# A change to a kernel

A Trainium2 kernel in raw Bass. Each change is traced through the code before it is run; then its result is given, and at the end why.

## The inputs

The reference program's inputs, by name, type and shape:

~~~text
L0_attn_hidden_states: float32 [4, 1024, 256]
L0_attn_Wq: float32 [256, 256]
L0_attn_bq: float32 [256]
L0_attn_Wk: float32 [256, 256]
L0_attn_bk: float32 [256]
L0_attn_Wv: float32 [256, 256]
L0_attn_bv: float32 [256]
L0_attn_Wo: float32 [256, 256]
L0_attn_bo: float32 [256]
L0_attn_emb_rel_k: float32 [1, 9, 16]
L0_attn_emb_rel_v: float32 [1, 9, 16]
L0_ffn_gate_w: float32 [256, 8]
L0_ffn_gate_b: float32 [8]
L0_ffn_w1: float32 [8, 256, 1024]
L0_ffn_w3: float32 [8, 256, 1024]
L0_ffn_w2: float32 [8, 1024, 256]
~~~

## The kernel

This version passes the check below. Parts that the changes do not touch are left out, as marked.

~~~python
import concourse.bass as bass
from concourse import mybir
from contextlib import ExitStack
F32 = mybir.dt.float32
BF16 = mybir.dt.bfloat16
ALU = mybir.AluOpType
ACT = mybir.ActivationFunctionType
AX = mybir.AxisListType
P = 128
NB, L, E = 4, 1024, 256
H, D = 16, 16
T = NB * L
NT = T // P
TB = L // P
KC = E // P
CH = 512
NC = T // CH
CT = CH // P
W = 4
NM = 2 * W + 1
# ... lines 21 to 25 left out
BW = P + 2 * W
X = 8
F = 1024
FC = F // P
TS = 2 * P
NS = 2 * T // TS + X - 1
N_ZERO = NS * TS // P // 6
FAR = -1e30
# ... lines 34 to 36 left out
def after(eng, sem, value):
    if not (isinstance(value, int) and value <= 0):
        eng.wait_ge(sem, value)
def scratch(nc):
    def dram(name, shape, dt):
        return nc.dram_tensor(name, shape, dt, kind="Internal").ap()
    return dict(
        xn=dram("xn_rows", [T, E], F32),
        q=dram("q_rows", [T, E], F32),
        k=dram("k_rows", [W + T + W, E], F32),
        v=dram("v_rows", [W + T + W, E], F32),
        vx=dram("vx_rows", [T, H * VW], F32),
        sq=dram("q_stack", [NB, H // HG, HG, ROWS, L], BF16),
        sk=dram("k_stack", [NB, H // HG, HG, ROWS, L], BF16),
# ... lines 51 to 57 stand in the diff
        def ps(name, shape, dt=F32):
            return ctx.enter_context(nc.psum_tensor("a_" + name, shape, dt))
        def sem(name):
            return ctx.enter_context(nc.semaphore("a_" + name))
# ... lines 62 to 66 left out
        relk = sb("relk", [P, NM])
        hmask = sb("hmask", [P, 8])
        rk = sb("rk", [P, NM, 8])
# ... lines 70 to 72 left out
        mv = sb("mv", [P, 3, CT])
        std = sb("std", [P, CT])
        rstd = sb("rstd", [P, CT])
        xn = sb("xn", [P, CT, E])
# ... lines 77 to 82 stand in the diff
        qrow = sb("qrow", [P, CT, E])
        krow = sb("krow", [P, CT, E])
        pT = ps("pT", [P, 2, CH])
        pqk = ps("pqk", [P, 2 * KC, CH])
        pv = ps("pv", [P, 2, CH])
        w_in, const_ok, x_in = sem("w_in"), sem("const_ok"), sem("x_in")
        dchain, var_ok, std_ok, xn_ok = sem("dchain"), sem("var_ok"), sem("std_ok"), sem("xn_ok")
        tp_ok, xnT_ok, qk_ok, v_ok, qkT_ok = sem("tp_ok"), sem("xnT_ok"), sem("qk_ok"), sem("v_ok"), sem("qkT_ok")
        rows_ok, rel_ok, qrow_ok, krow_ok = sem("rows_ok"), sem("rel_ok"), sem("qrow_ok"), sem("krow_ok")
        v_out, rel_out, rest_ok, bias_ok = sem("v_out"), sem("rel_out"), sem("rest_ok"), sem("bias_ok")
        part_ok = [sem(f"part_ok{i}") for i in range(3)]
        st_xn, st_rows, st_v, st_pad = sem("st_xn"), sem("st_rows"), sem("st_v"), sem("st_pad")
        st_part = [sem(f"st_part{i}") for i in range(3)]
# ... lines 96 to 99 left out
        RELW = NM * H
# ... lines 101 to 109 left out
        with nc.Block() as block:
            @block.sync
            def _(sp):
                sp.dma_start(xt[:], x_v[0]).then_inc(x_in, 16)
                for n, src in (("q", Wq), ("k", Wk), ("v", Wv)):
                    sp.dma_start(w[n][:], src.rearrange("(k p) e -> p k e", p=P)).then_inc(w_in, 16)
# ... lines 116 to 118 left out
                sp.dma_start(bvb[:], bv.rearrange("(o e) -> o e", o=1).broadcast_to([P, E])).then_inc(w_in, 16)
# ... lines 120 to 122 left out
                sp.dma_start(gw[:], gate_w.rearrange("(k p) e -> p k e", p=P)).then_inc(w_in, 16)
                sp.dma_start(gb[:], gate_b.rearrange("(o e) -> o e", o=1).broadcast_to([P, X])).then_inc(w_in, 16)
# ... lines 125 to 128 left out
                def put_xn(n):
                    sp.wait_ge(xn_ok, n + 1)
                    sp.dma_start(rows_view(dr["xn"])[n], xn[:]).then_inc(st_xn, 16)
                    if not isinstance(n, int) or n + 1 < NC:
                        sp.dma_start(xt[:], x_v[n + 1]).then_inc(x_in, 16)
                def put_part(n, b, u, p):
                    sp.wait_ge(part_ok[p], n + 1)
                    for a, (stack, (j0, j1, step)) in enumerate(((dr["sq"], Q_PLACES[p]), (dr["sk"], K_PLACES[p]))):
                        count = len(range(j0, j1, step))
                        for k in range(KC):
                            rows = stack[b, 2 * k:2 * k + 2, :, :, u * CH:(u + 1) * CH].rearrange(
                                "g h (d j) c -> (g h d) j c", j=6)
                            src = part[p][:, a * KC + k, :].rearrange("p (o c) -> p o c", o=1)
# ... lines 142 to 165 left out
            def _(pool):
                nc.gpsimd.memset(zpad[:], 0.0).then_inc(const_ok, 1)
                nc.gpsimd.memset(vx[:], 0.0).then_inc(const_ok, 1)
                pool.wait_ge(const_ok, 2)
                nc.gpsimd.memset(vx[:, :, :, D:D + 1], 1.0).then_inc(const_ok, 1)
                nc.gpsimd.memset(hmask[:], 1.0).then_inc(const_ok, 1)
                pool.wait_ge(const_ok, 4)
                nc.gpsimd.affine_select(out=hmask[:], in_=hmask[:], compare_op=ALU.is_ge, fill=0.0, base=0,
                                        pattern=[[-D, 8]], channel_multiplier=1).then_inc(const_ok, 1)
                pool.wait_ge(const_ok, 5)
                nc.gpsimd.affine_select(out=hmask[:], in_=hmask[:], compare_op=ALU.is_ge, fill=0.0, base=D - 1,
                                        pattern=[[D, 8]], channel_multiplier=-1).then_inc(const_ok, 1)
                pool.wait_ge(const_ok, 6)
                pool.wait_ge(w_in, 16 * N_LOAD)
                nc.gpsimd.tensor_tensor(rk[:], relk[:].rearrange("p (m o) -> p m o", o=1).broadcast_to([P, NM, 8]),
                                        hmask[:].rearrange("p (o h) -> p o h", o=1).broadcast_to([P, NM, 8]),
                                        ALU.mult).then_inc(const_ok, 1)
# ... lines 183 to 249 left out
            def _(act):
# ... lines 251 to 258 left out
                def chunk(n, u, b):
# ... lines 260 to 287 left out
                    nc.scalar.copy(part[1][:], rest[:]).then_inc(part_ok[1], 1)
                root(0)
                act.wait_ge(w_in, 16 * N_LOAD)
                nc.scalar.mul(bcol[:, 0, :], bcol[:, 0, :], float(D) ** -0.5).then_inc(bias_ok, 1)
# ... lines 292 to 295 left out
            def _(pe):
# ... lines 297 to 303 left out
                def chunk(n, u, b):
# ... lines 305 to 330 left out
                    for i in range(CT):
                        for k in range(KC):
                            o = (i % 2) * RG + k * NM * 8
                            last = nc.tensor.matmul(pv[:, i // 2, o:o + NM * 8], qkT[:, k, i * P:(i + 1) * P],
# ... lines 335 to 338 left out
                                                    start=(k == 0), stop=(k == KC - 1))
                    last.then_inc(rel_ok, 1)
                columns(0)
# ... lines 342 to 348 stand in the diff
    QUOTA = 52
    B1, B2, BP = 3, 3, 3
    with ExitStack() as ctx:
        def sb(name, shape, dt=F32):
            return ctx.enter_context(nc.sbuf_tensor("t_" + name, shape, dt))
        def ps(name, shape, dt=F32):
            return ctx.enter_context(nc.psum_tensor("t_" + name, shape, dt))
        def sem(name):
            return ctx.enter_context(nc.semaphore("t_" + name))
        def sems(name):
            return [sem(f"{name}{i}") for i in range(2)]
# ... lines 360 to 363 left out
        vx = sb("vx", [P, 2, TB, HG * VW])
        pr = sb("pr", [P, BP, HG, CH])
        mx = sb("mx", [P, HG, TB, 2])
        ma = sb("ma", [P, HG, TB])
        mb = sb("mb", [P, HG, TB])
# ... lines 369 to 380 stand in the diff
        s2 = ps("s2", [P, B2, CH])
        po = ps("po", [P, CH])
        misc = ps("misc", [P, CH])
        in1, in2, vin, ones_ok = sems("in1_"), sems("in2_"), sems("vin"), sem("ones_ok")
        zeros_ok = sem("zeros_ok")
        s1_ok, mx_ok, chain, mparts_ok, mt_ps_ok, mt_ok, m_in = (
            sem("s1_ok"), sem("mx_ok"), sem("chain"), sem("mparts_ok"), sem("mt_ps_ok"), sem("mt_ok"), sem("m_in"))
        s2_ok, exp_ok, pv_ok, ot_ok, otT_ok, oa_ok = (
            sem("s2_ok"), sem("exp_ok"), sem("pv_ok"), sem("ot_ok"), sem("otT_ok"), sem("oa_ok"))
        sq = dr["sq"].rearrange("b g h r c -> (b g) r h c")
        sk = dr["sk"].rearrange("b g h r c -> (b g) r h c")
        vd = dr["vx"].rearrange("(b i p) (g v) -> b g p i v", p=P, i=TB, v=HG * VW)
# ... lines 393 to 399 left out
        def load_window(eng, t, u, came):
            eng.dma_start(qw[:, u, :], q_v[t]).then_inc(came[u], 16)
            eng.dma_start(kw[:, u, :], bass.AP(k_v[t].tensor, k_v[t].offset, [[E, P], [1, NM * E]])).then_inc(came[u], 16)
        q_v = dr["q"].rearrange("(n p) e -> n p e", p=P)
        k_v = dr["k"][0:T, :].rearrange("(n p) e -> n p e", p=P)
        with nc.Block() as block:
            @block.sync
            def _(sp):
                def load1(g, u):
                    for dst, src in ((q1, sq), (k1, sk)):
                        sp.dma_start(dst[0:ROWS, u], src[g]).then_inc(in1[u], 16)
                def load2(g, b, gg, u):
                    for dst, src in ((q2, sq), (k2, sk)):
                        sp.dma_start(dst[0:ROWS, u], src[g]).then_inc(in2[u], 16)
                    sp.dma_start(vx[:, u], vd[b, gg]).then_inc(vin[u], 16)
                def maximum(g, u):
                    sp.wait_ge(mt_ok, g + 1)
# ... lines 417 to 433 stand in the diff
                    if more1:
                        sp.wait_ge(s1_ok, XS * (g + 2))
                        load1(g + 3, 1 - u)
                    maximum(g + 1, 1 - u)
                    if more2:
                        sp.wait_ge(pv_ok, 2 * TB * (g + 1))
# ... lines 440 to 442 left out
                step(0, 0, 2, 0)
                step(1, 0, 3, 1)
                with sp.Fori(0, NB - 2) as r:
                    for v in range(4):
                        step(4 * r + 2 + v, r + 1, v, v % 2)
                step(10, 3, 0, 0)
                step(11, 3, 1, 1)
                step(12, 3, 2, 0)
                step(13, 3, 3, 1, more1=False)
                step(14, 0, 0, 0, more1=False, more2=False)
            @block.gpsimd
            def _(pool):
# ... lines 455 to 468 stand in the diff
                        load_window(pool, t + 2, u, win_in)
                def load_rows(m):
                    after(pool, sent[m % 2], 2 * CT * 16 * (m // 2))
                    pool.dma_start(xn[:, m % 2], xn_v[m]).then_inc(xn_in[m % 2], 16)
                def send(t):
# ... lines 474 to 488 stand in the diff
                        for r in range((t - TB) * NT // (NT - TB), (t - TB + 1) * NT // (NT - TB)):
                            send(r)
                for u in range(2):
                    pool.wait_ge(sent[u], 16 * NT)
            @block.tensor
            def _(pe):
                def pass1(g, u, n):
                    h, i, half, bank = n // (2 * TB), n // 2 % TB, n % 2, turn(u, n, XS)
# ... lines 497 to 570 left out
                values(NG - 1, 1, 2 * TB - 1)
                output_rows(NG - 1, 1, NG)
            @block.vector
            def _(dve):
                CHAIN = 4
# ... lines 576 to 588 stand in the diff
                        scores = band[:, t, :, :].rearrange("p m h -> p (m h)")
                        nc.vector.tensor_tensor(scores, scores, dot[:], ALU.add).then_inc(band_ok, 1)
                    else:
                        dve.wait_ge(band_ok, t + 1)
                        nc.vector.tensor_reduce(bmax[:, t, :], band[:, t, :, :].rearrange("p m h -> p h m"),
                                                AX.X, ALU.max).then_inc(bmax_ok, 1)
                def maxima(b, v):
                    def link(ins, k):
                        ins.then_inc(chain, 1)
                        dve.wait_ge(chain, g * CHAIN + k)
                    g, u = NG // NB * b + v, v % 2
# ... lines 600 to 608 stand in the diff
                    dve.wait_ge(mx_ok, (g + 1) * XS)
                    link(nc.vector.tensor_tensor(ma[:], mx[:, :, :, 0], mx[:, :, :, 1], ALU.max), 1)
                    dve.wait_ge(bmax_ok, TB * (b + 1))
                    link(nc.vector.tensor_tensor(mb[:], ma[:], bmax_v[:, b, v], ALU.max), 2)
                    link(nc.vector.tensor_scalar(mparts[:, 0], mb[:], -1.0, None, ALU.mult), 3)
                    link(nc.vector.scalar_tensor_tensor(out=mparts[:, 1], in0=mb[:], scalar=-1.0, in1=mparts[:, 0],
                                                        op0=ALU.mult, op1=ALU.subtract), 4)
# ... lines 616 to 625 stand in the diff
                    maxima(0, v)
                with dve.Fori(1, NB - 1) as b:
                    for v in range(NG // NB):
# ... lines 629 to 631 left out
            @block.scalar
            def _(act):
                def copy_sums(g, half):
                    act.wait_ge(pv_ok, 2 * TB * g + TB * (half + 1))
                    after(act, otT_ok, 2 * g + half)
                    nc.scalar.copy(ot[:], po[:]).then_inc(ot_ok, 1)
                oa_v = oa[:].rearrange("p (b s i) (g h) v -> p b s g i h v", i=CT, s=2, h=HG)
                def keep_rows(b, v, half):
                    act.wait_ge(otT_ok, 2 * (NG // NB * b + v) + half + 1)
                    nc.scalar.copy(oa_v[:, b, half, v],
                                   misc[:].rearrange("p (i h v) -> p i h v", h=HG, v=VW)[:, :, :, 0:D + 1]).then_inc(oa_ok, 1)
                def keep_maximum(g):
                    act.wait_ge(mt_ps_ok, g + 1)
                    after(act, m_in, 16 * MROWS * g)
                    nc.scalar.copy(mt[:], misc[0:2 * HG * TB, 0:P // 2].bitcast(BF16)).then_inc(mt_ok, 1)
                def exps(b, v, before=None):
                    g, u = NG // NB * b + v, v % 2
                    for n in range(XS):
# ... lines 650 to 653 left out
                        nc.scalar.activation(pr[:, turn(u, k, 2 * TB), n % HG], s2[:, turn(u, n, XS)], ACT.Exp).then_inc(exp_ok, 1)
# ... lines 655 to 671 left out
                    for v in range(1, final + 1):
                        exps(b, v, (b, v - 1))
                for v in range(final + 1):
# ... lines 675 to 808 stand in the diff
            return ctx.enter_context(nc.sbuf_tensor("e_" + name, shape, dt))
        def ps(name, shape, dt=F32):
            return ctx.enter_context(nc.psum_tensor("e_" + name, shape, dt))
        def sem(name):
            return ctx.enter_context(nc.semaphore("e_" + name))
        def sems(name):
            return [sem(f"{name}{i}") for i in range(2)]
        ST = TS // P
# ... lines 817 to 823 left out
        sg = sb("sg", [P, 2, TS])
# ... lines 825 to 828 left out
        py = ps("py", [P, ST, CH])
        w_in, x_in, y_out = sems("w_in"), sems("x_in"), sems("y_out")
        xt_ps, xt_ok, a_ok, g_ok, h_ok, y_ps, y_ok = (
            sem("xt_ps"), sem("xt_ok"), sem("a_ok"), sem("g_ok"), sem("h_ok"), sem("y_ps"), sem("y_ok"))
        xs = dr["xs"].rearrange("(s i p) e -> s p i e", p=P, i=ST)
# ... lines 834 to 841 left out
        pick = sb("pick", [P, H, M0])
# ... lines 843 to 849 left out
        prod = sb("prod", [P, 2, NM, E])
# ... lines 851 to 862 left out
        c_in, set_ok, v_in = sem("c_in"), sem("set_ok"), sems("v_in")
        bs_ok, e_ok, prod_ok, et_ps_ok, et_ok, rv_ok = (
            sem("bs_ok"), sem("e_ok"), sem("prod_ok"), sem("et_ps_ok"), sem("et_ok"), sem("rv_ok"))
        chain, on_ok, on_ps_ok, ont_ok, att_ok, res_ok = (
            sem("chain"), sem("on_ok"), sem("on_ps_ok"), sem("ont_ok"), sem("att_ok"), sem("res_ok"))
# ... lines 868 to 872 left out
        def slots(eng, body):
# ... lines 874 to 892 left out
        with nc.Block() as block:
            @block.sync
            def _(sp):
                def load(s, u):
                    ex = sp.value_load(table[0:1, bass.ds(s, 1)], min_val=0, max_val=X - 1)
                    sp.dma_start(xr[:, u], xs[s]).then_inc(x_in[u], 16)
                    sp.dma_start(w1s[:, u], w1[ex].rearrange("(k p) f -> p k f", p=P)).then_inc(w_in[u], 16)
                    sp.dma_start(w3s[:, u], w3[ex].rearrange("(k p) f -> p k f", p=P)).then_inc(w_in[u], 16)
                    sp.dma_start(w2s[:, u], w2[ex].rearrange("(k p) f -> p k f", p=P)).then_inc(w_in[u], 16)
                def load_tile(t, u):
                    sp.dma_start(vs[:, u].rearrange("p m e -> p (m e)"), windows(t)).then_inc(v_in[u], 16)
                    sp.dma_start(xt[:, u, :], x_v[t]).then_inc(v_in[u], 16)
                def slot(s, u, k, tiles=True):
                    if not isinstance(s, int) or 0 < s < NS - 1:
                        sp.wait_ge(y_ps, s)
                        load(s + 1, 1 - u)
                    if tiles and not (isinstance(s, int) and s >= TSLOTS - 1):
                        for i in range(2):
                            sp.wait_ge(prod_ok, 2 * s + i + 1)
                            load_tile(2 * s + 2 + i, i)
                load(0, 0)
                load_tile(0, 0)
                load_tile(1, 1)
                sp.dma_start(wo[:], Wo.rearrange("(k p) e -> p k e", p=P)).then_inc(c_in, 16)
                sp.dma_start(bob[:], bo.rearrange("(o e) -> o e", o=1).broadcast_to([P, E])).then_inc(c_in, 16)
                for m in range(NM):
                    r = m % M0 * H
                    sp.dma_start(rv[r:r + H, m // M0, :], rel_v[0, m:m + 1, :].broadcast_to([H, D])).then_inc(c_in, 16)
                load(1, 1)
                slots(sp, slot)
# ... lines 923 to 1130 left out
def combine(nc, c, dr, dst, gates, res, out):
    I32 = mybir.dt.int32
    with ExitStack() as ctx:
        def sb(name, shape, dt=F32):
            return ctx.enter_context(nc.sbuf_tensor("c_" + name, shape, dt))
        def sem(name):
            return ctx.enter_context(nc.semaphore("c_" + name))
# ... lines 1138 to 1144 left out
        with nc.Block() as block:
            @block.gpsimd
            def _(pool):
                for t in range(NT):
                    u = t % BUF
                    after(pool, o_ok, t - BUF + 1)
                    for k in range(2):
                        nc.gpsimd.indirect_dma_start(
                            out=y[:, u, k, :], out_offset=None, in_=dr["ys"],
                            in_offset=bass.IndirectOffsetOnAxis(ap=dst[:, t, k:k + 1], axis=0)).then_inc(y_in[u], 16)
            @block.vector
            def _(dve):
                with dve.Fori(0, NT // BUF) as r:
                    for u in range(BUF):
                        t = BUF * r + u
                        dve.wait_ge(y_in[u], 32 * r + 32)
                        dve.wait_ge(o_out[u], 16 * r)
                        nc.vector.scalar_tensor_tensor(out=half[:, u, :], in0=y[:, u, 0, :], scalar=gates[:, t, 0:1],
                                                       in1=res[:, t, :], op0=ALU.mult, op1=ALU.add).then_inc(part_ok, 1)
                        dve.wait_ge(part_ok, t + 1)
                        nc.vector.scalar_tensor_tensor(out=o[:, u, :], in0=y[:, u, 1, :], scalar=gates[:, t, 1:2],
                                                       in1=half[:, u, :], op0=ALU.mult, op1=ALU.add).then_inc(o_ok, 1)
            @block.sync
            def _(sp):
                with sp.Fori(0, NT // BUF) as r:
                    for u in range(BUF):
                        t = BUF * r + u
                        sp.wait_ge(o_ok, t + 1)
                        sp.dma_start(out_v[t], o[:, u, :]).then_inc(o_out[u], 16)
                for u in range(BUF):
                    sp.wait_ge(o_out[u], 16 * NT // BUF)
def constants(nc, c):
    with ExitStack() as ctx:
        made = ctx.enter_context(nc.semaphore("const_made"))
        with nc.Block() as block:
            @block.gpsimd
            def _(pool):
                count = [0]
                def then(ins):
                    count[0] += 1
                    ins.then_inc(made, 1)
                    pool.wait_ge(made, count[0])
                for m in (c["ident"], c["ident16"]):
                    then(nc.gpsimd.memset(m[:], 0.0))
                    then(nc.gpsimd.affine_select(out=m[:], in_=m[:], compare_op=ALU.not_equal, fill=1.0, base=0,
                                                 pattern=[[-1, P]], channel_multiplier=1))
                then(nc.gpsimd.memset(c["far"][:], FAR))
                then(nc.gpsimd.affine_select(out=c["far"][:], in_=c["far"][:], compare_op=ALU.is_ge, fill=0.0, base=0,
                                             pattern=[[1, BW]], channel_multiplier=-1))
                then(nc.gpsimd.affine_select(out=c["far"][:], in_=c["far"][:], compare_op=ALU.is_ge, fill=0.0, base=2 * W,
                                             pattern=[[-1, BW]], channel_multiplier=1))
                then(nc.gpsimd.memset(c["edge"][:], 0.0))
                first = c["edge"][:].rearrange("p (b i) m -> p b i m", i=TB)[:, :, 0, :]
                final = c["edge"][:].rearrange("p (b i) m -> p b i m", i=TB)[:, :, TB - 1, :]
                then(nc.gpsimd.affine_select(out=first, in_=first, compare_op=ALU.is_ge, fill=FAR, base=-W,
                                             pattern=[[0, NB], [1, NM]], channel_multiplier=1))
                then(nc.gpsimd.affine_select(out=final, in_=final, compare_op=ALU.is_ge, fill=FAR, base=P - 1 + W,
                                             pattern=[[0, NB], [-1, NM]], channel_multiplier=-1))
def build(nc, x, Wq, bq, Wk, bk, Wv, bv, Wo, bo, rel_k, rel_v, gate_w, gate_b, w1, w3, w2, out, stages=9):
    with ExitStack() as ctx:
        def sb(name, shape, dt=F32):
            return ctx.enter_context(nc.sbuf_tensor(name, shape, dt))
        c = dict(ident=sb("ident", [P, P]), ident16=sb("ident16", [P, P], BF16), far=sb("far", [P, BW], BF16),
                 edge=sb("edge", [P, NT, NM]))
# ... lines 1209 to 1211 left out
        dr = scratch(nc)
        band = sb("band", [P, NT, NM, H])
        neg = sb("neg", [P, NT, H])
        oa = sb("oa", [P, NT, H, D + 1])
        dst = sb("dst", [P, NT, 2], mybir.dt.int32)
        gates = sb("gates", [P, NT, 2])
        table = sb("table", [1, NS], mybir.dt.int32)
        constants(nc, c)
        with ExitStack() as early:
# ... lines 1221 to 1233 stand in the diff
_INS = ['L0_attn_hidden_states', 'L0_attn_Wq', 'L0_attn_bq', 'L0_attn_Wk', 'L0_attn_bk', 'L0_attn_Wv', 'L0_attn_bv',
        'L0_attn_Wo', 'L0_attn_bo', 'L0_attn_emb_rel_k', 'L0_attn_emb_rel_v', 'L0_ffn_gate_w', 'L0_ffn_gate_b',
        'L0_ffn_w1', 'L0_ffn_w3', 'L0_ffn_w2']
# ... lines 1237 to 1250 left out
~~~

## The check

Each version is built for the chip and then run in the instruction-level simulator with its race detector on. The run must end, and the outputs must be finite and agree with the reference within bounds. A version can fail by a data race, a semaphore race, a deadlock, NaN or inf, wrong values, a read of memory that it has not written, or a refusal by the build. The simulator fills memory that was never written with NaN and refuses most reads of bytes that still belong to an earlier tile.

## Change 1, to the kernel above

~~~diff
--- before.py
+++ after.py
@@ -51,7 +51,7 @@
         xs=dram("slot_rows", [NS * TS, E], F32),
         ys=dram("slot_outputs", [NS * TS, E], F32),
     )
-def norm_and_project(nc, c, dr, x, Wq, bq, Wk, bk, Wv, bv, rel_k, gate_w, gate_b, band, logits):
+def norm_and_project(nc, c, dr, x, Wq, bq, Wk, bk, Wv, bv, rel_k, gate_w, gate_b, band, dst, gates, table):
     with ExitStack() as ctx:
         def sb(name, shape, dt=F32):
             return ctx.enter_context(nc.sbuf_tensor("a_" + name, shape, dt))
@@ -77,6 +77,7 @@
         xnT = sb("xnT", [P, 2, KC, CH])
         qkT = sb("qkT", [P, 2 * KC, CH])
         rest = sb("rest", [P, 2 * KC, CH])
+        logits = sb("logits", [P, NT, X])
         part = [sb(f"part{i}", [P, 2 * KC, CH], BF16) for i in range(3)]
         vrow = sb("vrow", [P, CT, E])
         vx = sb("vx", [P, CT, H, VW])
@@ -342,7 +343,8 @@
                 pe.wait_ge(w_in, 16 * N_LOAD)
                 pe.wait_ge(const_ok, 7)
                 chunks(pe, chunk)
-def attention(nc, c, dr, band, bmax, neg, oa, dst, zero):
+            route(nc, block, ctx, logits, rel_out, pT, dst, gates, table)
+def attention(nc, c, dr, band, bmax, neg, oa, dst):
     XS = 2 * TB * HG
     PIECES = 3
     MLEAD = 9
@@ -369,12 +371,13 @@
         mparts = sb("mparts", [P, 4, HG, TB], BF16)
         mt = sb("mt", [2 * HG * TB, P], BF16)
         ot = sb("ot", [P, CH])
+        zero = sb("zero", [P, 1, E])
         xn = sb("xn", [P, 2, CT, E])
         qw = sb("qw", [P, 2, E])
         kw = sb("kw", [P, 2, NM * E])
-        prod = sb("prod", [P, NM, H * D])
+        prod = sb("prod", [P, 2, NM, H * D])
         dot = sb("dot", [P, NM * H])
-        xn_in, sent, zero_out = sems("xn_in"), sems("sent"), sem("zero_out")
+        xn_in, sent, zero_ok, zero_out = sems("xn_in"), sems("sent"), sem("zero_ok"), sem("zero_out")
         win_early, win_in = sems("win_early"), sems("win_in")
         mul_ok, sum_ok, band_ok, bmax_ok = sem("mul_ok"), sem("sum_ok"), sem("band_ok"), sem("bmax_ok")
         s1 = ps("s1", [P, B1, CH])
@@ -417,17 +420,18 @@
                     for j in range(MROWS):
                         sp.dma_start(q2[ROWS + j:ROWS + j + 1, u].rearrange("o h (i t) -> o (h i) t", t=P),
                                      mt[j * HG * TB:(j + 1) * HG * TB, :]).then_inc(m_in, 16)
-                zeros = dr["xs"].rearrange("(z p r) e -> z p (r e)", p=P, r=6)
+                zeros = dr["xs"].rearrange("(z p r) e -> z p r e", p=P, r=6)
                 load1(0, 0)
                 load_window(sp, 0, 0, win_early)
                 load_window(sp, 1, 1, win_early)
                 load2(0, 0, 0, 0)
                 load1(1, 1)
+                sp.wait_ge(zero_ok, 1)
                 for t in range(2, TB + 2):
                     sp.wait_ge(mul_ok, t - 1)
                     load_window(sp, t, t % 2, win_early)
                     for z in range((t - 2) * N_ZERO // TB, (t - 1) * N_ZERO // TB):
-                        sp.dma_start(zeros[z], zero[:]).then_inc(zero_out, 16)
+                        sp.dma_start(zeros[z], zero[:].broadcast_to([P, 6, E])).then_inc(zero_out, 16)
                 maximum(0, 0)
                 load2(1, 0, 1, 1)
                 def step(g, b2, g2, u, more1=True, more2=True):
@@ -455,14 +459,15 @@
                 for u in range(2):
                     nc.gpsimd.memset(k2[ROWS:ROWS + MROWS, u], 1.0).then_inc(ones_ok, 1)
                 pool.wait_ge(ones_ok, 2)
+                nc.gpsimd.memset(zero[:], 0.0).then_inc(zero_ok, 1)
                 xn_v = dr["xn"].rearrange("(c i p) e -> c p i e", p=P, i=CT)
                 def window_products(t, u, k, more=True):
                     if t < TB + 2:
                         pool.wait_ge(win_early[u], 32 * (k + 1))
                     else:
                         pool.wait_ge(win_in[u], 32 * (k + 1 - (TB + 2) // 2))
-                    after(pool, sum_ok, PIECES * t)
-                    nc.gpsimd.tensor_tensor(prod[:], kw[:, u, :].rearrange("p (m e) -> p m e", m=NM),
+                    after(pool, sum_ok, PIECES * (t - 1))
+                    nc.gpsimd.tensor_tensor(prod[:, u], kw[:, u, :].rearrange("p (m e) -> p m e", m=NM),
                                             qw[:, u:u + 1, :].broadcast_to([P, NM, E]), ALU.mult).then_inc(mul_ok, 1)
                     if more:
                         pool.wait_ge(mul_ok, t + 1)
@@ -474,15 +479,16 @@
                     m = t // CT
                     if t == 0:
                         pool.wait_ge(zero_out, 16 * N_ZERO)
-                        load_rows(0)
                     if t % CT == 0:
-                        if m + 1 < NC:
+                        if 1 < m + 1 < NC:
                             load_rows(m + 1)
                         pool.wait_ge(xn_in[m % 2], 16 * (m // 2 + 1))
                     for k in range(2):
                         nc.gpsimd.indirect_dma_start(
                             out=dr["xs"], out_offset=bass.IndirectOffsetOnAxis(ap=dst[:, t, k:k + 1], axis=0),
                             in_=xn[:, m % 2, t % CT, :], in_offset=None).then_inc(sent[m % 2], 16)
+                load_rows(0)
+                load_rows(1)
                 for t in range(NT):
                     window_products(t, t % 2, t // 2, more=TB <= t < NT - 2)
                     if t >= TB:
@@ -576,13 +582,13 @@
                 bmax_v = bmax[:].rearrange("p (b i) (g h) -> p b g h i", i=TB, h=HG)
                 neg_v = neg[:].rearrange("p (b i) (g h) -> p b g h i", i=TB, h=HG)
                 first = [2, 3, 4, 6, 7]
-                def window(t, piece):
+                def window(t, u, piece):
                     M = NM // PIECES
                     if piece < PIECES:
                         dve.wait_ge(mul_ok, t + 1)
                         nc.vector.tensor_reduce(
                             dot[:, piece * M * H:(piece + 1) * M * H],
-                            prod[:, piece * M:(piece + 1) * M, :].rearrange("p m (h d) -> p (m h) d", d=D),
+                            prod[:, u, piece * M:(piece + 1) * M, :].rearrange("p m (h d) -> p (m h) d", d=D),
                             AX.X, ALU.add).then_inc(sum_ok, 1)
                     elif piece == PIECES:
                         dve.wait_ge(sum_ok, PIECES * (t + 1))
@@ -600,9 +606,9 @@
                     g0, more = isinstance(b, int) and g == 0, not isinstance(b, int) or b < NB - 1
                     for n in range(XS):
                         if g0 and n % 8 in first:
-                            window(n // 8, first.index(n % 8))
+                            window(n // 8, n // 8 % 2, first.index(n % 8))
                         elif more and n // 4 in range(4, 4 + PIECES + 2) and n % 4 == 0 and not g0:
-                            window(TB * (b + 1) + 2 * v, n // 4 - 4)
+                            window(TB * (b + 1) + 2 * v, 0, n // 4 - 4)
                         dve.wait_ge(s1_ok, g * XS + n + 1)
                         nc.vector.reduce_max(mx[:, n // (2 * TB), n // 2 % TB, n % 2:n % 2 + 1],
                                              s1[:, turn(u, n, XS), :], AX.X).then_inc(mx_ok, 1)
@@ -616,10 +622,10 @@
                     nc.vector.tensor_tensor(neg_v[:, b, v], mparts[:, 0], mparts[:, 1], ALU.add).then_inc(mparts_ok, 1)
                     if g0:
                         for piece in range(PIECES + 2):
-                            window(TB, piece)
+                            window(TB, 0, piece)
                     if more:
                         for piece in range(PIECES + 2):
-                            window(TB * (b + 1) + 2 * v + 1, piece)
+                            window(TB * (b + 1) + 2 * v + 1, 1, piece)
                 nc.vector.memset(mparts[:], 0.0).then_inc(zeros_ok, 1)
                 dve.wait_ge(zeros_ok, 1)
                 for v in range(NG // NB):
@@ -675,134 +681,130 @@
                     exps(NB - 1, v, (NB - 1, v - 1) if v else (NB - 2, final))
                 copy_sums(NG - 1, 1)
                 keep_rows(NB - 1, final, 1)
-def route(nc, c, logits, dst, gates, table, zero):
+def route(nc, block, ctx, logits, logits_ok, psum, dst, gates, table):
     I32 = mybir.dt.int32
-    with ExitStack() as ctx:
-        def sb(name, shape, dt=F32):
-            return ctx.enter_context(nc.sbuf_tensor("r_" + name, shape, dt))
-        def sem(name):
-            return ctx.enter_context(nc.semaphore("r_" + name))
-        KMAX = T // TS
-        iota_e = sb("iota_e", [P, X])
-        iota_k = sb("iota_k", [P, KMAX])
-        iota_s = sb("iota_s", [1, NS])
-        iota_i = sb("iota_i", [P, NS], I32)
-        tri = sb("tri", [P, P], BF16)
-        ones = sb("ones", [P, P], BF16)
-        m = sb("m", [P, 2, NT])
-        eq = sb("eq", [P, NT, X])
-        cand = sb("cand", [P, NT, X])
-        first = sb("first", [P, 2, NT])
-        hot = sb("hot", [P, 2, NT, X])
-        rest = sb("rest", [P, NT, X])
-        gap = sb("gap", [P, NT])
-        eg = sb("eg", [P, NT])
-        sg = sb("sg", [P, NT])
-        chosen = sb("chosen", [P, NT, X], BF16)
-        total = sb("total", [P, NT, X])
-        scan = sb("scan", [P, 2, NT, X])
-        over = sb("over", [P, X, KMAX])
-        slots = sb("slots", [P, X])
-        ends = sb("ends", [P, 2, X])
-        start = sb("start", [P, X])
-        place = sb("place", [P, NT, X])
-        pick = sb("pick", [P, 2, NT, X])
-        where = sb("where", [P, 2, NT])
-        past = sb("past", [1, NS, X])
-        tab = sb("tab", [1, NS])
-        pc = ctx.enter_context(nc.psum_tensor("r_pc", [P, NT * X], F32))
-        pt = ctx.enter_context(nc.psum_tensor("r_pt", [P, NT * X], F32))
-        made, chain, gap_ok, eg_ok, chosen_ok, count_ok, dst_ok = (
-            sem("made"), sem("chain"), sem("gap_ok"), sem("eg_ok"), sem("chosen_ok"), sem("count_ok"), sem("dst_ok"))
-        CONST = 7
-        def over_x(a):
-            return a.rearrange("p (n o) -> p n o", o=1).broadcast_to([P, NT, X])
-        def over_n(a):
-            return a.rearrange("p (o e) -> p o e", o=1).broadcast_to([P, NT, X])
-        with nc.Block() as block:
-            @block.gpsimd
-            def _(pool):
-                count = [0]
-                def then(ins):
-                    count[0] += 1
-                    ins.then_inc(made, 1)
-                    pool.wait_ge(made, count[0])
-                then(nc.gpsimd.iota(iota_i[:], [[1, NS]], base=0, channel_multiplier=0))
-                nc.gpsimd.memset(tri[:], 1.0).then_inc(made, 1)
-                nc.gpsimd.memset(ones[:], 1.0).then_inc(made, 1)
-                count[0] += 2
-                then(nc.gpsimd.memset(zero[:], 0.0))
-                then(nc.gpsimd.affine_select(out=tri[:], in_=tri[:], compare_op=ALU.is_gt, fill=0.0, base=0,
-                                             pattern=[[1, P]], channel_multiplier=-1))
-                then(nc.gpsimd.tensor_copy(iota_s[:], iota_i[0:1, :]))
-                then(nc.gpsimd.tensor_copy(iota_e[:], iota_i[:, 0:X]))
-            @block.vector
-            def _(dve):
-                count = [0]
-                def then(ins):
-                    count[0] += 1
-                    ins.then_inc(chain, 1)
-                    dve.wait_ge(chain, count[0])
-                dve.wait_ge(made, CONST)
-                then(nc.vector.tensor_scalar(iota_k[:], iota_i[:, 0:KMAX], float(TS), None, ALU.mult))
-                for k, src in ((0, logits), (1, rest)):
-                    then(nc.vector.tensor_reduce(m[:, k, :], src[:], AX.X, ALU.max))
-                    then(nc.vector.tensor_tensor(eq[:], src[:], over_x(m[:, k, :]), ALU.is_equal))
-                    then(nc.vector.scalar_tensor_tensor(out=cand[:], in0=eq[:], scalar=-float(X), in1=over_n(iota_e[:]),
-                                                        op0=ALU.mult, op1=ALU.add))
-                    then(nc.vector.tensor_reduce(first[:, k, :], cand[:], AX.X, ALU.min))
-                    then(nc.vector.tensor_scalar_add(first[:, k, :], first[:, k, :], float(X)))
-                    then(nc.vector.tensor_tensor(hot[:, k], over_n(iota_e[:]), over_x(first[:, k, :]), ALU.is_equal))
-                    if k == 0:
-                        then(nc.vector.scalar_tensor_tensor(out=rest[:], in0=hot[:, 0], scalar=FAR, in1=logits[:],
-                                                            op0=ALU.mult, op1=ALU.add))
-                nc.vector.tensor_tensor(chosen[:], hot[:, 0], hot[:, 1], ALU.add).then_inc(chosen_ok, 1)
-                nc.vector.tensor_tensor(gap[:], m[:, 1, :], m[:, 0, :], ALU.subtract).then_inc(gap_ok, 1)
-                dve.wait_ge(eg_ok, 1)
-                then(nc.vector.tensor_scalar_add(sg[:], eg[:], 1.0))
-                then(nc.vector.reciprocal(gates[:, :, 0], sg[:]))
-                then(nc.vector.tensor_tensor(gates[:, :, 1], eg[:], gates[:, :, 0], ALU.mult))
-                dve.wait_ge(count_ok, 1)
-                nc.vector.tensor_copy(total[:], pt[:].rearrange("p (n e) -> p n e", e=X))
-                then(nc.vector.tensor_copy(scan[:, 0], pt[:].rearrange("p (n e) -> p n e", e=X)))
-                a, step = 0, 1
-                while step < NT:
-                    then(nc.vector.tensor_copy(scan[:, 1 - a, 0:step, :], scan[:, a, 0:step, :]))
-                    then(nc.vector.tensor_tensor(scan[:, 1 - a, step:, :], scan[:, a, step:, :], scan[:, a, 0:NT - step, :], ALU.add))
-                    a, step = 1 - a, 2 * step
-                then(nc.vector.tensor_tensor(over[:], scan[:, a, NT - 1, :].rearrange("p (e o) -> p e o", o=1).broadcast_to([P, X, KMAX]),
-                                             iota_k[:].rearrange("p (o k) -> p o k", o=1).broadcast_to([P, X, KMAX]), ALU.is_gt))
-                then(nc.vector.tensor_reduce(slots[:], over[:], AX.X, ALU.add))
-                then(nc.vector.tensor_copy(ends[:, 0, :], slots[:]))
-                b, step = 0, 1
-                while step < X:
-                    then(nc.vector.tensor_copy(ends[:, 1 - b, 0:step], ends[:, b, 0:step]))
-                    then(nc.vector.tensor_tensor(ends[:, 1 - b, step:], ends[:, b, step:], ends[:, b, 0:X - step], ALU.add))
-                    b, step = 1 - b, 2 * step
-                then(nc.vector.tensor_tensor(start[:], ends[:, b, :], slots[:], ALU.subtract))
-                then(nc.vector.tensor_scalar(start[:], start[:], float(TS), None, ALU.mult))
-                then(nc.vector.tensor_tensor(place[:], scan[:, a], total[:], ALU.subtract))
-                then(nc.vector.tensor_tensor(place[:], place[:], pc[:].rearrange("p (n e) -> p n e", e=X), ALU.add))
-                then(nc.vector.tensor_tensor(place[:], place[:], over_n(start[:]), ALU.add))
-                for k in range(2):
-                    then(nc.vector.tensor_tensor(pick[:, k], hot[:, k], place[:], ALU.mult))
-                    then(nc.vector.tensor_reduce(where[:, k, :], pick[:, k], AX.X, ALU.add))
-                then(nc.vector.tensor_tensor(past[:], iota_s[:].rearrange("p (s o) -> p s o", o=1).broadcast_to([1, NS, X]),
-                                             ends[0:1, b, :].rearrange("p (o e) -> p o e", o=1).broadcast_to([1, NS, X]), ALU.is_ge))
-                then(nc.vector.tensor_reduce(tab[:], past[:], AX.X, ALU.add))
-                then(nc.vector.tensor_scalar_min(tab[:], tab[:], float(X - 1)))
-                then(nc.vector.tensor_copy(table[:], tab[:]))
-                nc.vector.tensor_copy(dst[:], where[:].rearrange("p k n -> p n k")).then_inc(dst_ok, 1)
-            @block.scalar
-            def _(act):
-                act.wait_ge(gap_ok, 1)
-                nc.scalar.activation(eg[:], gap[:], ACT.Exp).then_inc(eg_ok, 1)
-            @block.tensor
-            def _(pe):
-                pe.wait_ge(made, CONST)
-                pe.wait_ge(chosen_ok, 1)
-                nc.tensor.matmul(pc[:], tri[:], chosen[:].rearrange("p n e -> p (n e)"), start=True, stop=True)
-                nc.tensor.matmul(pt[:], ones[:], chosen[:].rearrange("p n e -> p (n e)"), start=True, stop=True).then_inc(count_ok, 1)
+    def sb(name, shape, dt=F32):
+        return ctx.enter_context(nc.sbuf_tensor("r_" + name, shape, dt))
+    def sem(name):
+        return ctx.enter_context(nc.semaphore("r_" + name))
+    KMAX = T // TS
+    iota_e = sb("iota_e", [P, X])
+    iota_k = sb("iota_k", [P, KMAX])
+    iota_s = sb("iota_s", [1, NS])
+    iota_i = sb("iota_i", [P, NS], I32)
+    tri = sb("tri", [P, P], BF16)
+    ones = sb("ones", [P, P], BF16)
+    m = sb("m", [P, 2, NT])
+    eq = sb("eq", [P, NT, X])
+    cand = sb("cand", [P, NT, X])
+    first = sb("first", [P, 2, NT])
+    hot = sb("hot", [P, 2, NT, X])
+    rest = sb("rest", [P, NT, X])
+    gap = sb("gap", [P, NT])
+    eg = sb("eg", [P, NT])
+    sg = sb("sg", [P, NT])
+    chosen = sb("chosen", [P, NT, X], BF16)
+    total = sb("total", [P, NT, X])
+    scan = sb("scan", [P, 2, NT, X])
+    over = sb("over", [P, X, KMAX])
+    slots = sb("slots", [P, X])
+    ends = sb("ends", [P, 2, X])
+    start = sb("start", [P, X])
+    place = sb("place", [P, NT, X])
+    pick = sb("pick", [P, 2, NT, X])
+    where = sb("where", [P, 2, NT])
+    past = sb("past", [1, NS, X])
+    tab = sb("tab", [1, NS])
+    pc, pt = psum[:, 0, 0:NT * X], psum[:, 1, 0:NT * X]
+    made, chain, gap_ok, eg_ok, chosen_ok, count_ok, dst_ok = (
+        sem("made"), sem("chain"), sem("gap_ok"), sem("eg_ok"), sem("chosen_ok"), sem("count_ok"), sem("dst_ok"))
+    CONST = 6
+    def over_x(a):
+        return a.rearrange("p (n o) -> p n o", o=1).broadcast_to([P, NT, X])
+    def over_n(a):
+        return a.rearrange("p (o e) -> p o e", o=1).broadcast_to([P, NT, X])
+    @block.gpsimd
+    def _(pool):
+        count = [0]
+        def then(ins):
+            count[0] += 1
+            ins.then_inc(made, 1)
+            pool.wait_ge(made, count[0])
+        then(nc.gpsimd.iota(iota_i[:], [[1, NS]], base=0, channel_multiplier=0))
+        then(nc.gpsimd.memset(tri[:], 1.0))
+        then(nc.gpsimd.memset(ones[:], 1.0))
+        then(nc.gpsimd.affine_select(out=tri[:], in_=tri[:], compare_op=ALU.is_gt, fill=0.0, base=0,
+                                     pattern=[[1, P]], channel_multiplier=-1))
+        then(nc.gpsimd.tensor_copy(iota_s[:], iota_i[0:1, :]))
+        then(nc.gpsimd.tensor_copy(iota_e[:], iota_i[:, 0:X]))
+    @block.vector
+    def _(dve):
+        count = [0]
+        def then(ins):
+            count[0] += 1
+            ins.then_inc(chain, 1)
+            dve.wait_ge(chain, count[0])
+        dve.wait_ge(made, CONST)
+        dve.wait_ge(logits_ok, NC)
+        then(nc.vector.tensor_scalar(iota_k[:], iota_i[:, 0:KMAX], float(TS), None, ALU.mult))
+        for k, src in ((0, logits), (1, rest)):
+            then(nc.vector.tensor_reduce(m[:, k, :], src[:], AX.X, ALU.max))
+            then(nc.vector.tensor_tensor(eq[:], src[:], over_x(m[:, k, :]), ALU.is_equal))
+            then(nc.vector.scalar_tensor_tensor(out=cand[:], in0=eq[:], scalar=-float(X), in1=over_n(iota_e[:]),
+                                                op0=ALU.mult, op1=ALU.add))
+            then(nc.vector.tensor_reduce(first[:, k, :], cand[:], AX.X, ALU.min))
+            then(nc.vector.tensor_scalar_add(first[:, k, :], first[:, k, :], float(X)))
+            then(nc.vector.tensor_tensor(hot[:, k], over_n(iota_e[:]), over_x(first[:, k, :]), ALU.is_equal))
+            if k == 0:
+                then(nc.vector.scalar_tensor_tensor(out=rest[:], in0=hot[:, 0], scalar=FAR, in1=logits[:],
+                                                    op0=ALU.mult, op1=ALU.add))
+        nc.vector.tensor_tensor(chosen[:], hot[:, 0], hot[:, 1], ALU.add).then_inc(chosen_ok, 1)
+        nc.vector.tensor_tensor(gap[:], m[:, 1, :], m[:, 0, :], ALU.subtract).then_inc(gap_ok, 1)
+        dve.wait_ge(eg_ok, 1)
+        then(nc.vector.tensor_scalar_add(sg[:], eg[:], 1.0))
+        then(nc.vector.reciprocal(gates[:, :, 0], sg[:]))
+        then(nc.vector.tensor_tensor(gates[:, :, 1], eg[:], gates[:, :, 0], ALU.mult))
+        dve.wait_ge(count_ok, 1)
+        nc.vector.tensor_copy(total[:], pt.rearrange("p (n e) -> p n e", e=X))
+        then(nc.vector.tensor_copy(scan[:, 0], pt.rearrange("p (n e) -> p n e", e=X)))
+        a, step = 0, 1
+        while step < NT:
+            then(nc.vector.tensor_copy(scan[:, 1 - a, 0:step, :], scan[:, a, 0:step, :]))
+            then(nc.vector.tensor_tensor(scan[:, 1 - a, step:, :], scan[:, a, step:, :], scan[:, a, 0:NT - step, :], ALU.add))
+            a, step = 1 - a, 2 * step
+        then(nc.vector.tensor_tensor(over[:], scan[:, a, NT - 1, :].rearrange("p (e o) -> p e o", o=1).broadcast_to([P, X, KMAX]),
+                                     iota_k[:].rearrange("p (o k) -> p o k", o=1).broadcast_to([P, X, KMAX]), ALU.is_gt))
+        then(nc.vector.tensor_reduce(slots[:], over[:], AX.X, ALU.add))
+        then(nc.vector.tensor_copy(ends[:, 0, :], slots[:]))
+        b, step = 0, 1
+        while step < X:
+            then(nc.vector.tensor_copy(ends[:, 1 - b, 0:step], ends[:, b, 0:step]))
+            then(nc.vector.tensor_tensor(ends[:, 1 - b, step:], ends[:, b, step:], ends[:, b, 0:X - step], ALU.add))
+            b, step = 1 - b, 2 * step
+        then(nc.vector.tensor_tensor(start[:], ends[:, b, :], slots[:], ALU.subtract))
+        then(nc.vector.tensor_scalar(start[:], start[:], float(TS), None, ALU.mult))
+        then(nc.vector.tensor_tensor(place[:], scan[:, a], total[:], ALU.subtract))
+        then(nc.vector.tensor_tensor(place[:], place[:], pc.rearrange("p (n e) -> p n e", e=X), ALU.add))
+        then(nc.vector.tensor_tensor(place[:], place[:], over_n(start[:]), ALU.add))
+        for k in range(2):
+            then(nc.vector.tensor_tensor(pick[:, k], hot[:, k], place[:], ALU.mult))
+            then(nc.vector.tensor_reduce(where[:, k, :], pick[:, k], AX.X, ALU.add))
+        then(nc.vector.tensor_tensor(past[:], iota_s[:].rearrange("p (s o) -> p s o", o=1).broadcast_to([1, NS, X]),
+                                     ends[0:1, b, :].rearrange("p (o e) -> p o e", o=1).broadcast_to([1, NS, X]), ALU.is_ge))
+        then(nc.vector.tensor_reduce(tab[:], past[:], AX.X, ALU.add))
+        then(nc.vector.tensor_scalar_min(tab[:], tab[:], float(X - 1)))
+        then(nc.vector.tensor_copy(table[:], tab[:]))
+        nc.vector.tensor_copy(dst[:], where[:].rearrange("p k n -> p n k")).then_inc(dst_ok, 1)
+    @block.scalar
+    def _(act):
+        act.wait_ge(gap_ok, 1)
+        nc.scalar.activation(eg[:], gap[:], ACT.Exp).then_inc(eg_ok, 1)
+    @block.tensor
+    def _(pe):
+        pe.wait_ge(made, CONST)
+        pe.wait_ge(chosen_ok, 1)
+        nc.tensor.matmul(pc, tri[:], chosen[:].rearrange("p n e -> p (n e)"), start=True, stop=True)
+        nc.tensor.matmul(pt, ones[:], chosen[:].rearrange("p n e -> p (n e)"), start=True, stop=True).then_inc(count_ok, 1)
 def finish_and_experts(nc, c, dr, x, Wo, bo, rel_v, band, neg, oa, w1, w3, w2, table):
     with ExitStack() as ctx:
         def sb(name, shape, dt=F32):
@@ -1221,13 +1223,10 @@
             def sb_early(name, shape, dt=F32):
                 return early.enter_context(nc.sbuf_tensor(name, shape, dt))
             bmax = sb_early("bmax", [P, NT, H])
-            logits = sb_early("logits", [P, NT, X])
-            norm_and_project(nc, c, dr, x, Wq, bq, Wk, bk, Wv, bv, rel_k, gate_w, gate_b, band, logits)
+            norm_and_project(nc, c, dr, x, Wq, bq, Wk, bk, Wv, bv, rel_k, gate_w, gate_b, band, dst, gates, table)
             if stages < 2: return
-            zero = sb_early("zero", [P, 6 * E])
-            route(nc, c, logits, dst, gates, table, zero)
             if stages == 2: return
-            attention(nc, c, dr, band, bmax, neg, oa, dst, zero)
+            attention(nc, c, dr, band, bmax, neg, oa, dst)
             if stages < 4: return
         finish_and_experts(nc, c, dr, x, Wo, bo, rel_v, band, neg, oa, w1, w3, w2, table)
         combine(nc, c, dr, dst, gates, oa[:].rearrange("p n h v -> p n (h v)")[:, :, 0:E], out)
~~~

### Trace

1. The hunks in order.
 - `norm_and_project` takes `dst, gates, table` in place of `logits`.
 - `logits [P, NT, X]` becomes a tensor of that function.
 - After the last engine body of that block, `route(nc, block, ctx, logits, rel_out, pT, dst, gates, table)` is called.
 - `attention` loses the `zero` argument. It gains `zero [P, 1, E]`, a doubled `prod` and the semaphore `zero_ok`.
 - The zero DMAs broadcast `zero` over 6 rows, after `sp.wait_ge(zero_ok, 1)`.
 - Pool: memset of `zero`, products into `prod[:, u]`, a looser `sum_ok` wait, and `load_rows(0)`, `load_rows(1)` up front.
 - Vector: `window(t, u, piece)` reads `prod[:, u]`.
 - `route` has no block of its own, no `zero` memset, `CONST = 6`, a `logits_ok` wait, and PSUM taken from `pT`.
 - `build` drops `logits`, `zero` and the separate `route` call.

2. Does `made` reach exactly what its waiters expect? The Pool increments are iota 1, tri 2, ones 3, affine_select 4, `iota_s` 5 and `iota_e` 6. Each goes through `then`, which waits for its own count. `CONST = 6` equals the last, so the vector and tensor engines start only when all six are done. The removed seventh was `memset(zero[:])`.

3. PSUM in `route`. Norm holds `pT` 2 banks, `pqk` 4 and `pv` 2, which is all 8, so two new tensors would not fit. `pc` and `pt` are `psum[:, 0, 0:256]` and `psum[:, 1, 0:256]` (NT*X = 32*8), 1 KiB each in one bank. Each matmul has `start=True, stop=True`, so old data and bits in the bank do not matter.

4. Can PE write `pT` while norm still reads it? PE waits `chosen_ok`. That increment follows the vector engine's `dve.wait_ge(logits_ok, NC)`, with `rel_out` as `logits_ok` and NC = 8. By the names, rel matmuls of a chunk need `qkT`, which needs `qk` matmuls, which need `xnT`, the evacuation of `pT`. That chain puts the last `pT` evacuation before the rel matmuls. The lines that read `pT` (183 to 287) are left out. Printed lines hold nothing that reads it later.

5. Are `logits` whole when `route` reads them? `rel_ok` is attached to `last`, once per chunk. Behind the left-out lines 335 to 338 ends a second matmul, one that runs over `start=(k == 0)`, after the rel matmul. The evacuation and the increment of `rel_out` are left out, so one per chunk, covering `logits`, cannot be read off. NC is the value that fits one per chunk over 8 chunks. This stays a risk, not a finding.

6. The rest of `route` against its old form. `eg` is waited by `eg_ok`, `pt` by `count_ok` on the second matmul, and the TensorE page of the Trainium skill states that matmuls complete in program order, so `pc` is complete too. The vector reads of `pc` and `pt` come after that count. Gates, `table` and `dst` are written inside norm's block and first read in the later functions. All names are prefixed `r_`, so `r_rest` does not meet `a_rest`. A second body per engine in one block is appended behind the first in program order. How the builder treats it is not printed.
   Waits: ACT waits `gap_ok` from the vector engine, the vector engine waits `eg_ok`, PE waits `chosen_ok`. Norm waits on no semaphore of `route`, so no cycle forms.

7. Space in `attention`. `zero` and `logits` (6144 + 1024) left, `zero` (1024) and one more `prod` (9216) came, net +3072 bytes. With HG = 4 and VW = 32 (misc's 512 columns are 4*4*32):
   q1, k1, q2, k2 at 16384 each 65536 (shapes inferred; lines 360 to 363 left out), vx 8192, pr 24576, mx/ma/mb/mparts/mt 256+128+128+256+256 = 1024, ot 2048, zero 1024, xn 8192, qw 2048, kw 18432, prod 18432, dot 576. Sum 150080.
   Outer tensors: ident 512, ident16 256, far 272, edge 1152, band 18432, neg 2048, oa 34816, dst 256, gates 256, table 156, bmax 2048. Sum 60204.
   Total 210284. The SBUF page gives about 208 KiB usable, so about 2,500 bytes remain, if lines 1209 to 1211 allocate nothing large. For norm the added `route` tensors are about 15 KiB onto a far smaller total.

8. The doubled `prod`. Product t writes slot t % 2, last used by t-2. Its wait is `sum_ok >= 3*(t-1)`. At t = 2 that is 3, the sums of tile 0; at t = 8 it is 21, tiles 0 to 6; at t = 31 it is 90, tiles 0 to 29. For t = 0 and 1 `after` skips a value <= 0. Sums rise in order on one engine, so the count names the tile.

9. Does the vector engine read the slot that was written? First group: tile `n // 8`, slot `n // 8 % 2`. `window(TB, 0, piece)`: tile 8, slot 0. `TB * (b + 1) + 2 * v` is even, slot 0; the `+ 1` form is odd, slot 1. `mul_ok >= t + 1` covers product t, and Pool being one ahead only raises the count. `dot` stays single, but the `elif piece == PIECES` add and its `band_ok` wait precede the next tile's piece 0.

10. `kw` and `qw` reloads: SP waits `mul_ok >= t - 1` before loading tile t, so tile t-2's product is done. Pool waits `mul_ok >= t + 1` before `load_window(t + 2)`. Running ahead by one tile therefore leaves them ordered; each of `win_early[u]` and `win_in[u]` has one tile in flight.

11. Zero fill. Pool memsets `zero` after `ones_ok` 2; SP waits `zero_ok` 1 before any use. Pool waits on nothing from SP before that memset in the printed lines, so no cycle. N_ZERO = 39*256//128//6 = 13, and 13*6*128 = 9984 = 39*256 rows, complete. Source `[P, 1, E]` broadcast to `[P, 6, E]` matches `z p r e`. The DMA page allows a source to repeat. The first scatter still waits `zero_out` 16*13.

12. Early `load_rows`. m = 0 and 1 pass `after` at 0 and use slots 0 and 1 with their own `xn_in`. In `send`, m = 0 skips because `1 < 1` is false. m = 1 loads 2 after `sent[0] >= 128`, which is 4 tiles * 2 * 16. m = 2 loads 3 after `sent[1] >= 128`; m = 7 loads none. Each slot's earlier `xn_in` was already waited, so no two fills share a count. The reads of `dr["xn"]` now come earlier in attention; whether norm ends with a wait on `st_xn` is in left-out lines, as for the stacks that `load1` reads at once.

13. Deadlock over the early windows: SP's last early load, t = 9, waits `mul_ok` 8, so products 0 to 7. Product 7 needs `sum_ok` 18, tiles 0 to 5, which the vector engine sums at n up to 47 of group 0. It moves.

14. Nothing printed fails. The riskiest new access is PE's write of `pc` into `pT` and the vector read of `logits`, closed by `dve.wait_ge(logits_ok, NC)` ahead of `chosen_ok`, with the increment of `rel_out` unseen. Next come the narrow SBUF margin and the second bodies in one block. The forecast is that the version passes.

Verdict before the run: it passes the check (chance of passing: 77 in 100).

### Result

The version passed the check.

## Why change 1 passed

A near version failed with a data race:

~~~text
RaceCondition: Single-core race (core 0)
READ(r_tri) without proper synchronization with prior op WRITE(r_tri) which is Pool instruction #25, but this READ is only synchronized with Pool instructions through #24.
Prior Instruction I-2256 :  PL Memset wait:S[r_made]>=1 out=[dt.bfloat16@r_tri_set:[[128, 128], [1, 128]]] mode=Const constant=16256  update:S[r_made]++1
Current Instruction I-2258 :  PL TensorScalarAffineSelect out=[dt.bfloat16@r_tri_set:[[128, 128], [1, 128]]] in=[R[Pool_zero], dt.bfloat16@r_tri_set:[[128, 128], [1, 128]]] base=0 pattern=[[1, 128]] channel_multiplier=-1 compare_op=AluOpType.is_gt fill_value=nan  update:S[r_made]++1
~~~

From that version to this one:

~~~diff
--- before.py
+++ after.py
@@ -732,7 +732,6 @@
             pool.wait_ge(made, count[0])
         then(nc.gpsimd.iota(iota_i[:], [[1, NS]], base=0, channel_multiplier=0))
-        nc.gpsimd.memset(tri[:], 1.0).then_inc(made, 1)
-        nc.gpsimd.memset(ones[:], 1.0).then_inc(made, 1)
-        count[0] += 2
+        then(nc.gpsimd.memset(tri[:], 1.0))
+        then(nc.gpsimd.memset(ones[:], 1.0))
         then(nc.gpsimd.affine_select(out=tri[:], in_=tri[:], compare_op=ALU.is_gt, fill=0.0, base=0,
                                      pattern=[[1, P]], channel_multiplier=-1))
~~~

The easiest place to break was the Pool chain in `route`. In the older passing kernel the memsets of `tri` and `ones` had no wait of their own. They were covered by the next line, `then(nc.gpsimd.memset(zero[:], 0.0))`: its wait for `made` at 4 needs all four increments, so it held back the `affine_select` that reads `tri`. Moving the zero fill to `attention` deletes that line and its wait.

The near version kept the two bare memsets with `count[0] += 2`. Its `affine_select` then issued with nothing waited since the iota. The message fits: I-2256, the memset, carries `wait:S[r_made]>=1`; I-2258 reads `r_tri` with no wait, synchronised only through Pool #24 while the write is #25.

Here `then(nc.gpsimd.memset(tri[:], 1.0))` waits for 2 and the `ones` memset for 3, so the read follows the completed write. `CONST = 6` equals the six increments.

The rule behind the message: the checker orders a Pool read after an earlier Pool write only through a wait or an explicit drain. The GPSIMD page of the Trainium skill states the hazard for partitions that a different core wrote. Both operands start at partition 0, so each core rereads its own 16. The near version on a chip: not run, effect unclear.

The trace in hindsight. The forecast was right. Step 2 decided it with "Each goes through `then`, which waits for its own count", though no step names the read of `tri` that this wait protects, and step 14 ranks other risks instead.

Step 2 is false in "The removed seventh was `memset(zero[:])`": it was the fourth of seven increments, before the `affine_select`, and its wait was the old protection. Step 13 is false in "sums at n up to 47": tile 5 sums at n%8 of 2, 3 and 4, so the last is at n = 44. Step 6 is false in "first read in the later functions" for `gates`: `route` itself reads `gates[:, :, 0]` back to make `gates[:, :, 1]`, and the wait in the `then` around the reciprocal orders that read.

Steps 4, 5 and 12 rested on left-out lines, and step 7 on inferred shapes. The pass settles for the simulator that `logits`, `pT` and the `xn` rows are ordered, that space suffices and that second bodies in one block build.

To carry over. When a Pool instruction that carried a semaphore wait is moved out of a chain, check which earlier bare Pool writes that wait also covered, and whether the next reader of those bytes still has a wait before it.
